# A change to a kernel

A Trainium2 kernel in raw Bass. Each change is traced through the code before it is run; then its result is given, and at the end why.

## The inputs

From the reference program:

~~~python
kernel_name = 'mk_audio_tower_d1_tok_audfeat256_r4_925321'
~~~

The reference program's inputs, by name, type and shape:

~~~text
x: float32 [128, 64, 750]
L0_tok_w: float32 [1, 64]
L0_tok_b: float32 [1]
L0_attn_w_qkv: float32 [192, 64]
L0_attn_b_qkv: float32 [192]
L0_attn_w_proj: float32 [64, 64]
L0_attn_b_proj: float32 [64]
L0_attn_scale: float32 []
L0_attn_riem_scale: float32 []
L0_attn_grassman_scale: float32 []
L0_attn_bn_gamma: float32 [24]
L0_attn_bn_beta: float32 [24]
L0_attn_bn_mean: float32 [24]
L0_attn_bn_var: float32 [24]
L0_attn_conv_w: float32 [8, 24]
L0_attn_conv_b: float32 [8]
L0_ffn_route_id: int32 [64]
L0_ffn_Wi: float32 [128, 64]
L0_ffn_bi: float32 [128]
L0_ffn_Wr: float32 [2, 16, 128, 128]
L0_ffn_br: float32 [2, 16, 128]
L0_ffn_Ws: float32 [2, 1, 128, 128]
L0_ffn_bs: float32 [2, 1, 128]
L0_ffn_Wo: float32 [64, 128]
L0_ffn_bo: float32 [64]
~~~

## The kernel

This version passes the check below. Parts that the changes do not touch are left out, as marked.

~~~python
from contextlib import ExitStack
import numpy as np
import concourse.bass as bass
import concourse.mybir as mybir
F32 = mybir.dt.float32
BF16 = mybir.dt.bfloat16
I32 = mybir.dt.int32
ALU = mybir.AluOpType
ACT = mybir.ActivationFunctionType
AX = mybir.AxisListType
B, C, T = 128, 64, 750
WIN = 8
N = (T + WIN - 1) // WIN
NP = 96
TP = N * WIN
H, D = 8, 8
PAIRS = B // 2
NT, NTAU = 6, 12
HID, EXP, LAYERS = 128, 16, 2
GP = 16
# ... lines 21 to 31 left out
    for quarter in range(4):
        mm = pe.matmul(ps_score[32 * quarter:32 * quarter + 32, 0:TP // 4], k["score_w"][:, n, :],
                       x_g[:, a, n, quarter * (TP // 4):(quarter + 1) * (TP // 4)], start=(n == 0), stop=(n == GP - 1))
    return mm
def constants(nc, p, x_g, x_in, ps_score, k):
    sem = nc.semaphore
    with ExitStack() as ctx:
# ... lines 39 to 45 left out
        mix_rows = ctx.enter_context(nc.sbuf_tensor("mix_rows", [128, 64], F32))
# ... lines 47 to 53 left out
        cols = k["cols"]
# ... lines 55 to 57 left out
        ps_t = ctx.enter_context(nc.psum_tensor("ps_t", [128, 2, 512], F32))
# ... lines 59 to 79 left out
        def _(pool):
            done = 0
            def step(ins):
                nonlocal done
                done += 1
                ins.then_inc(pool_step, 1)
                pool.wait_ge(pool_step, done)
            def diagonal(view, base, pattern, mult):
                step(pool.affine_select(out=view, in_=view, compare_op=ALU.not_equal, fill=1.0, base=base,
                                        pattern=pattern, channel_multiplier=mult))
# ... lines 90 to 107 left out
            step(pool.affine_select(out=m, in_=m, compare_op=ALU.is_ge, fill=0.0, base=0,
                                    pattern=[[-8, 16]], channel_multiplier=1))
            step(pool.affine_select(out=m, in_=m, compare_op=ALU.is_ge, fill=0.0, base=7,
                                    pattern=[[8, 16]], channel_multiplier=-1))
            m = k["pair_mask"][:]
            step(pool.affine_select(out=m, in_=m, compare_op=ALU.is_ge, fill=0.0, base=0,
                                    pattern=[[-2, PAIRS]], channel_multiplier=1))
            step(pool.affine_select(out=m, in_=m, compare_op=ALU.is_ge, fill=0.0, base=1,
                                    pattern=[[2, PAIRS]], channel_multiplier=-1))
# ... lines 117 to 123 left out
            step(pool.tensor_tensor(k["den_w"][:].rearrange("p (o d) -> p o d", o=8),
                                    k["hmask"][:].unsqueeze(2).broadcast_to([128, 8, 8]),
                                    ones[:].unsqueeze(2).broadcast_to([128, 8, 8]), ALU.mult))
        @block.vector
        def _(dve):
            done = 0
            def step(ins):
                nonlocal done
                done += 1
                ins.then_inc(dve_step, 1)
                dve.wait_ge(dve_step, done)
# ... lines 135 to 151 left out
            step(dve.tensor_tensor(k["conv_const"], k["conv_const"], dot_sum[:], ALU.add))
            step(dve.tensor_scalar(k["conv1"], k["conv1"], bn_col[:, 0, 0:1], cols[:, 6:7], ALU.mult, ALU.mult))
# ... lines 154 to 175 left out
            step(dve.tensor_tensor(route_f[:, 1, :], route_f[:, 1, :], route_f[:, 2, :], ALU.mult))
            step(dve.tensor_scalar(route_f[:, 3, :], route_f[:, 0, :], 0.0, float(EXP), ALU.max, ALU.min))
            step(dve.tensor_scalar(route_f[:, 3, :], route_f[:, 3, :], -float(EXP), None, ALU.add))
            step(dve.tensor_tensor(route_f[:, 3, :], route_f[:, 3, :], route_f[:, 1, :], ALU.mult))
            step(dve.tensor_scalar(k["route"][:, :], route_f[:, 3, :], float(EXP), None, ALU.add))
            dve.wait_ge(pool_step, marks["pool"])
            step(dve.tensor_reduce(k["delta"][:], k["delta_q"][:].rearrange("p q m -> p m q"), AX.X, ALU.add))
# ... lines 183 to 189 stand in the diff
            step(dve.tensor_reduce(k["mask4"][:], k["mask16"][:].rearrange("p (j g) -> p g j", g=4), AX.X, ALU.add))
            step(dve.tensor_tensor(mix_rows[:].rearrange("p (o m) -> p o m", o=8),
                                   conv2.unsqueeze(2).broadcast_to([128, 8, 8]),
# ... lines 193 to 199 stand in the diff
            act.wait_ge(dve_step, marks["bn"])
            act.activation(bn_rows[:, 3, :], bn_rows[:, 3, :], ACT.Sqrt).then_inc(act_step, 1)
            act.activation(bn_col[:, :, 1], bn_col[:, :, 1], ACT.Sqrt).then_inc(act_step, 1)
            act.wait_ge(pool_step, marks["pool"])
            for half in range(2):
                act.activation(k["pair_sel"][:, half].rearrange("p n (b c) -> p (n b) c", b=2),
                               row_sel[:, half, :].unsqueeze(2).broadcast_to([128, 32, C]), ACT.Copy)
        @block.tensor
        def _(pe):
# ... lines 209 to 212 left out
            mm = pe.transpose(ps_t[0:64, 1, 0:128], wi_in[:, :], k["ident"][:])
            for s in range(4):
                mm = pe.matmul(ps_t[64:128, 0, s * 128:s * 128 + 128], w_in[:, s, :], k["ident"][:], start=True, stop=True)
            mm.then_inc(pe_step, 1)
            pe.matmul(ps_t[64:128, 1, 0:128], wi_in[:, :], k["ident"][:], start=True, stop=True)
            pe.transpose(ps_t[:, 1, 128:192], wo_in[:, :], k["ident"][0:64, 0:64])
            pe.transpose(ps_t[:, 1, 192:227], bias_in[0:35, :], k["ident"][0:35, 0:35]).then_inc(pe_step, 1)
            pe.wait_ge(dve_step, marks["x"])
# ... lines 221 to 229 stand in the diff
PAD_GAP = 1e30
def load_quarter(eng, x, x_g, x_in, g, a, q):
    rows = x.rearrange("b f t -> (b f) t").rearrange("(n p) t -> p n t", p=128)
    at = g * GP + 4 * q
    eng.dma_start(x_g[:, a, 4 * q:4 * q + 4, 0:T],
                  rows[:, slice(at, at + 4) if isinstance(g, int) else bass.ds(at, 4), :]).then_inc(x_in[a][q], 16)
def pool_windows(nc, x, x_g, x_in, ps_score, tokens, k):
    sem = nc.semaphore
    HP = GP // 2
    with ExitStack() as ctx:
# ... lines 240 to 292 left out
        def parted(eng, i, a, part):
            if part == "hi":
                eng.wait_ge(s["weights_done"], i + 1)
                eng.activation(parts[0:64, a, 0, :], flat, ACT.Copy).then_inc(s["hi_done"], 1)
            if part == "rest":
                eng.wait_ge(s["hi_done"], i + 1)
                eng.tensor_tensor(rest[:], flat, parts[0:64, a, 0, :], ALU.subtract).then_inc(s["rest_done"], 1)
            if part == "mid":
                eng.wait_ge(s["rest_done"], i + 1)
                eng.activation(mid[:], rest[:], ACT.Copy).then_inc(s["mid_done"], 1)
                eng.wait_ge(s["mid_done"], i + 1)
                eng.activation(parts[64:128, a, 0, :], mid[:], ACT.Copy).then_inc(s["mid_moved"], 1)
            if part == "lo":
                eng.wait_ge(s["mid_done"], i + 1)
                eng.tensor_tensor(parts[0:64, a, 1, :], rest[:], mid[:], ALU.subtract).then_inc(s["lo_done"], 1)
        @block.scalar
        def _(act):
            def softmax(i, a, part):
                if part == 0:
                    if not (isinstance(i, int) and i == 0):
                        act.wait_ge(s["scores_done"], i)
                    for quarter in range(4):
                        rows = slice(32 * quarter, 32 * quarter + 32)
                        half, at = divmod(quarter, 2)
# ... lines 317 to 319 left out
                if part == 1:
                    act.wait_ge(s["shifted"], i + 1)
                    act.activation(soft[:], soft[:], ACT.Exp).then_inc(s["exps"], 1)
# ... lines 323 to 326 left out
            def group(g, a, twin, has_next):
                for n in range(HP):
# ... lines 329 to 331 left out
                    act.activation(halves(w_odd[:, n % 2, :]), ps_spread[:, 2:4, 0:HALF], ACT.Copy).then_inc(s["odd_out"], 1)
# ... lines 333 to 355 left out
        def _(dve):
            def softmax(i, part):
                def over(view):
                    return view.unsqueeze(2).broadcast_to([64, N // 2, WIN])
                if part == 0:
                    dve.wait_ge(s["scores_out"], i + 1)
                    dve.tensor_reduce(stat[:, 0, :], soft[:], AX.X, ALU.max).then_inc(s["maxima"], 1)
                    dve.wait_ge(s["maxima"], i + 1)
                    dve.tensor_tensor(soft[:], soft[:], over(stat[:, 0, :]), ALU.subtract).then_inc(s["shifted"], 1)
                if part == 1:
                    dve.wait_ge(s["exps"], i + 1)
                    dve.tensor_reduce(stat[:, 1, :], soft[:], AX.X, ALU.add).then_inc(s["sums_done"], 1)
                    dve.wait_ge(s["sums_done"], i + 1)
                    dve.reciprocal(stat[:, 2, :], stat[:, 1, :]).then_inc(s["inv_done"], 1)
                    dve.wait_ge(s["inv_done"], i + 1)
                    dve.tensor_tensor(soft[:], soft[:], over(stat[:, 2, :]), ALU.mult).then_inc(s["weights_done"], 1)
            def pooled(g, n, which, view):
                at = slice(g * GP + n, g * GP + n + 1) if isinstance(g, int) else bass.ds(g * GP + n, 1)
# ... lines 374 to 392 left out
def span(c, n):
    return slice(c * n, c * n + n) if isinstance(c, int) else bass.ds(c * n, n)
def staggered(eng, count, stages):
    last = max(lag for lag, _ in stages)
# ... lines 397 to 409 left out
def later(c, behind):
    return not isinstance(c, int) or c >= behind
def centre(nc, x_cm, xc, rstd_t, width, k, o_cm=None):
    sem = nc.semaphore
    tag = "c1_" if o_cm is not None else "c0_"
    with ExitStack() as ctx:
        names = "added proj_done mean_done centered squared var_done std_done rstd_done turned"
        s = {n: ctx.enter_context(sem(tag + n)) for n in names.split()}
        sq = ctx.enter_context(nc.sbuf_tensor(tag + "sq", [128, 2, CP, width], F32))
# ... lines 419 to 428 left out
        def rows(bank):
            return bank.rearrange("p (r m) -> p r m", r=CP)
        @block.tensor
        def _(pe):
# ... lines 433 to 441 left out
            def variance(c, a):
                pe.wait_ge(s["squared"], c + 1)
                for r in range(CP):
                    col = (c * CP + r) * 2
# ... lines 446 to 462 left out
        def _(dve):
            def add(c, a):
# ... lines 465 to 467 left out
            def subtract(c, a):
# ... lines 469 to 487 left out
def project(nc, xc, rstd_t, gram, v_dram, top_dram, k):
    sem = nc.semaphore
    with ExitStack() as ctx:
# ... lines 491 to 502 left out
        tok = ctx.enter_context(nc.sbuf_tensor("tok", [96, 2, CP, 2, 192], F32))
# ... lines 504 to 526 left out
        def _(pe):
            def spread(c, a):
# ... lines 529 to 538 left out
            def grams(c, a):
                pe.wait_ge(gram_out, c)
                pe.wait_ge(tok_out, CP * (c + 1))
                for r in range(CP):
                    for b in range(2):
                        for j in range(4):
                            rows = tok[0:N, a, r, b, 32 * j:32 * j + 32]
# ... lines 546 to 559 left out
        def _(dve):
# ... lines 561 to 575 left out
            def grams_out(c, a):
                dve.wait_ge(gram_done, c + 1)
                dve.tensor_tensor(own[:, a], ps_gram[:, 0:256].rearrange("p (b g e) -> p b e g", g=4, e=D),
                                  k["mask4"][:].unsqueeze(1).unsqueeze(1).broadcast_to([128, 2 * CP, D, 4]), ALU.mult).then_inc(gram_out, 1)
# ... lines 580 to 582 left out
def orthogonalise(nc, p, gram, m_t, top_dram, xn, q_cm, k_cm, k):
    sem = nc.semaphore
    KH = 2 * H
    with ExitStack() as ctx:
# ... lines 587 to 600 left out
        top = ctx.enter_context(nc.sbuf_tensor("top", [128, D, KH, D], F32))
        rows = ctx.enter_context(nc.sbuf_tensor("head_rows", [128, KH, D, D], F32))
# ... lines 603 to 617 left out
        def _(sp):
            sp.dma_start(top[:].rearrange("p n k d -> p (n k d)"), top_dram.rearrange("b m f -> b (m f)")).then_inc(top_in, 16)
# ... lines 620 to 628 left out
        def _(act):
            def queries_keys(c, a):
                for s, out in enumerate((q_cm, k_cm)):
                    act.wait_ge(qk_done, 2 * c + s + 1)
                    act.activation(out[:, span(c, CP), :], ps_turn[:, 4 + 2 * a + s, 0:CP * NP].rearrange("p (r m) -> p r m", r=CP),
                                   ACT.Identity, bias=k["qkv_bias"][:, s:s + 1]).then_inc(qk_out, 1)
            act.wait_ge(top_in, 16)
            act.activation(aug[:, :, :, 2 * D:3 * D], top[:].rearrange("p n k d -> p k d n"), ACT.Copy).then_inc(top_turned, 1)
# ... lines 637 to 639 left out
            for n, (l, lo, hi) in enumerate(EXPERT_BANKS):
                act.wait_ge(experts_done, n + 1)
                act.activation(k["ffn_w"][:, lo:hi, l, 0:HID], ps_turn[:, 4 + n % 4, 0:HID * (hi - lo)].rearrange("p (e f) -> p e f", f=HID),
                               ACT.Copy).then_inc(experts_out, 1)
# ... lines 644 to 650 left out
            def step(ins):
                count(ins)
                dve.wait_ge(dve_step, done)
# ... lines 654 to 716 left out
        def _(pe):
# ... lines 718 to 721 left out
            def queries_keys(c, a):
                if later(c, 2):
                    pe.wait_ge(qk_out, 2 * (c - 1))
                for s in range(2):
                    pe.matmul(ps_turn[:, 4 + 2 * a + s, 0:CP * NP], k["w_bd"][:, s, :], xn[:, span(c, CP), :], start=True, stop=True).then_inc(qk_done, 1)
# ... lines 727 to 745 left out
            pe.wait_ge(dve_step, marks["m"])
            for d in range(D):
                mm = pe.transpose(ps_turn[:, 2 + d // 4, 128 * (d % 4):128 * (d % 4) + 128],
                                  m_sum[:, d].rearrange("p b h e -> p (b h e)"), k["ident"][:])
                if d % 4 == 3:
                    mm.then_inc(m_turned, 1)
EXPERT_BANKS = [(l, EXP, EXP + 1) for l in range(LAYERS)] + [(l, e, e + 4) for l in range(LAYERS) for e in range(0, EXP, 4)]
# ... lines 753 to 763 stand in the diff
        def sb(name, shape):
            return ctx.enter_context(nc.sbuf_tensor(name, shape, F32))
        m_blk = sb("m_blk", [128, 2, 16, D])
        k_blk = sb("k_blk", [128, 2, NTAU, 2, 4, 8])
        k_mix = sb("k_mix", [128, 2, NTAU, H, 8])
        v_rep = sb("v_rep", [128, 2, 2, NT * C])
        v_blk = sb("v_blk", [128, 2, 2, NT, C])
        k_turn = sb("k_turn", [128, 2, NP])
        q_st = sb("q_st", [128, 2, N])
        sq = sb("sq", [128, 2, 2, NT, N])
        top = sb("row_max", [128, 2, N])
        top_o = sb("row_max_o", [N, 2, H])
# ... lines 776 to 787 stand in the diff
            with eng.Fori(1, PAIRS // 2 - 1) as twice:
                step(2 * twice, 0, True, True, True)
                step(2 * twice + 1, 1, True, True, True)
            step(PAIRS - 2, 0, True, True, True)
            step(PAIRS - 1, 1, True, True, False)
        @block.sync
        def _(sp):
            def load(i, a):
                if later(i, 2):
                    sp.wait_ge(s["keys_used"], i - 1)
                sp.dma_start(q_st[:, a, :], q_cm[:, span(i, 1), 0:N].rearrange("p i n -> p (i n)")).then_inc(q_in[a], 16)
                if later(i, 2):
                    sp.wait_ge(s["v_ready"], i - 1)
                for b in range(2):
                    src = v_dram[span(2 * i + b, 1)].rearrange("b mi (mj t) f -> mi mj (b t f)", t=NT)
                    for mi in range(2):
                        sp.dma_start(v_rep[64 * mi:64 * mi + 64, a, b, :], src[mi].unsqueeze(0).broadcast_to([8, 8, NT * C])).then_inc(v_in[a], 16)
# ... lines 805 to 810 left out
        def _(pool):
            def values(j, a, n):
                pool.wait_ge(v_in[a], 64 * n)
                if later(j, 2):
                    pool.wait_ge(s["av_done"], j - 1)
                for b in range(2):
                    vb = pool.tensor_tensor(v_blk[:, a, b].rearrange("p t (o d) -> p (t o) d", o=H),
                                            v_rep[:, a, b].rearrange("p (t o d) -> p (t o) d", o=H, t=NT),
# ... lines 819 to 837 stand in the diff
            build(1, 1, 1)
            with pool.Fori(1, PAIRS // 2) as twice:
                build(2 * twice, 0, twice)
                build(2 * twice + 1, 1, twice + 1)
            values(PAIRS - 1, 1, PAIRS // 2)
        @block.tensor
# ... lines 844 to 953 stand in the diff
            denominators(PAIRS - 1, 1, None)
        @block.scalar
        def _(act):
            def turned_out(i, a):
# ... lines 958 to 1022 stand in the diff
    sem = nc.semaphore
    with ExitStack() as ctx:
        names = ("masked rstd_done xn_done hid_done hid_out sel_done lay_done even_out odd_out "
                 "wo_done summed turned row_out")
        s = {n: ctx.enter_context(sem("f_" + n)) for n in names.split()}
        stored = [ctx.enter_context(sem(f"out_stored{a}")) for a in range(2)]
        def sb(name, shape):
            return ctx.enter_context(nc.sbuf_tensor(name, shape, F32))
# ... lines 1031 to 1035 left out
        rows = sb("rows", [N, 2, CP, 2 * C])
# ... lines 1037 to 1043 left out
        def _(sp):
            def store(c, a):
                sp.wait_ge(s["row_out"], c + 1)
                sp.dma_start(out[span(c, 2 * CP)].rearrange("b n f -> n b f"),
                             rows[:, a].rearrange("n r (b f) -> n (r b) f", b=2)).then_inc(stored[a], 16)
# ... lines 1049 to 1052 left out
        def _(pool):
            def select(c, a):
                if later(c, 2):
                    pool.wait_ge(s["rstd_done"], c - 1)
                pool.tensor_tensor(rstd_of[:, a], rstd_t[:, 0:N].unsqueeze(1).broadcast_to([128, CP, N]),
                                   k["pair_mask"][:, span(c, CP)].unsqueeze(2).broadcast_to([128, CP, N]), ALU.mult).then_inc(s["masked"], 1)
# ... lines 1059 to 1061 left out
                for r in range(CP):
                    e = pool.value_load(k["route"][0:1, span(c * CP + r, 1)], min_val=0, max_val=EXP)
                    pool.tensor_copy(w_sel[:, a, r].rearrange("p l f -> p (l f)"),
                                     k["ffn_w"][:, bass.ds(e, 1)].rearrange("p e l f -> p (e l f)")).then_inc(s["sel_done"], 1)
            staggered(pool, NCH, [(0, select)])
        @block.tensor
        def _(pe):
            def spread(c, a):
# ... lines 1070 to 1108 left out
        def _(act):
            def hidden_out(c, a):
                act.wait_ge(s["lay_done"], 2 * CP * c)
                act.wait_ge(s["hid_done"], 2 * c + 1)
                act.activation(flat(hid[:, 0, 0]), ps[:, 3, 0:W], ACT.Relu, bias=k["ffn_bias"][:, 34:35]).then_inc(s["hid_out"], 1)
            def even(c, a):
                for u in range(0, 2 * CP, 2):
# ... lines 1116 to 1119 left out
                    act.activation(hid[:, l + 1, :, r, :], ps[:, LAYER_BANKS[r], 0:2 * N].rearrange("p (b n) -> p b n", b=2), ACT.Relu,
                                   bias=w_sel[:, a, r, l, HID:HID + 1]).then_inc(s["even_out"], 1)
            def rows_out(c, a):
# ... lines 1123 to 1125 left out
                act.activation(rows[:, a].rearrange("p r f -> p (r f)"), ps[0:N, TURN_BANK, :], ACT.Copy).then_inc(s["row_out"], 1)
            staggered(act, NCH, [(1, hidden_out), (1, even), (2, rows_out)])
        @block.vector
        def _(dve):
            def hidden_out(c, a):
                dve.wait_ge(s["lay_done"], 2 * CP * c)
                dve.wait_ge(s["hid_done"], 2 * c + 2)
                dve.tensor_scalar(flat(hid[:, 0, 1]), ps[:, 7, 0:W], k["ffn_bias"][:, 34:35], 0.0, ALU.add, ALU.max).then_inc(s["hid_out"], 1)
            def residual(c, a):
                dve.wait_ge(s["wo_done"], c + 1)
                dve.wait_ge(s["turned"], c)
                dve.scalar_tensor_tensor(out=final[:], in0=ps[:, WO_BANK, 0:W].rearrange("p (r n) -> p r n", r=CP), scalar=k["out_bias"],
                                         in1=h1[:, span(c, CP), 0:N], op0=ALU.add, op1=ALU.add).then_inc(s["summed"], 1)
# ... lines 1139 to 1144 left out
            def odd(c, a):
                for u in range(1, 2 * CP, 2):
# ... lines 1147 to 1150 left out
                    dve.tensor_scalar(hid[:, l + 1, :, r, :], ps[:, LAYER_BANKS[r], 0:2 * N].rearrange("p (b n) -> p b n", b=2),
                                      w_sel[:, a, r, l, HID:HID + 1], 0.0, ALU.add, ALU.max).then_inc(s["odd_out"], 1)
            staggered(dve, NCH, [(1, hidden_out), (2, residual), (0, normed), (1, odd)])
def audio_layer(nc, p, out, debug=None):
    with ExitStack() as ctx:
        def sb(name, shape, dt=F32):
            return ctx.enter_context(nc.sbuf_tensor(name, shape, dt))
        cols = sb("cols", [128, 56])
        k = {
            "ident": sb("ident", [128, 128]), "mask4": sb("mask4", [128, 4]),
                        "mean_w": sb("mean_w", [128, 128]), "w_bd": sb("w_bd", [128, 4, 128]), "w_tok": sb("w_tok", [128, 2, 192]),
# ... lines 1162 to 1170 stand in the diff
            "route_in": sb("route_in", [1, PAIRS], I32), "route": sb("route", [1, PAIRS], I32),
        }
        tokens = sb("tokens", [128, PAIRS, NP])
        v_dram = nc.dram_tensor("v_rows", (B, 2, NP // 2, C), F32).ap()
        top_dram = nc.dram_tensor("top_rows", (B, D, 2 * C), F32).ap()
        with ExitStack() as first:
            x_g = first.enter_context(nc.sbuf_tensor("x_g", [128, 2, GP, TP], F32))
            k["score_w"] = first.enter_context(nc.sbuf_tensor("score_w", [128, GP, 32], F32))
            k["pair_sel"] = first.enter_context(nc.sbuf_tensor("pair_sel", [128, 2, GP, 128], BF16))
            ps_score = first.enter_context(nc.psum_tensor("ps_score", [128, 512], F32))
            x_in = [[first.enter_context(nc.semaphore(f"x_in{a}{q}")) for q in range(GROUP_LOADS)] for a in range(2)]
            constants(nc, p, x_g, x_in, ps_score, k)
            pool_windows(nc, p["x"], x_g, x_in, ps_score, tokens, k)
        with nc.sbuf_tensor("q_cm", [128, PAIRS, NP], F32) as q_cm, nc.sbuf_tensor("k_cm", [128, PAIRS, NP], F32) as k_cm, \
                nc.sbuf_tensor("m_t", [128, PAIRS, D], F32) as m_t, nc.sbuf_tensor("rstd_t", [128, NP], F32) as rstd_t:
            with nc.sbuf_tensor("gram", [128, B, D], F32) as gram:
                with nc.sbuf_tensor("xc", [128, PAIRS, NP], F32) as xc:
# ... lines 1188 to 1193 left out
def laid_out(given):
    g = {name.replace("L0_", "").replace("attn_", "").replace("ffn_", ""): np.asarray(a) for name, a in given.items()}
    def col(a):
# ... lines 1197 to 1217 left out
    rows = [np.tile(g["b_qkv"], 2), g["bn_gamma"], g["bn_beta"], g["bn_mean"], g["bn_var"]]
# ... lines 1219 to 1239 left out
~~~

## The check

Each version is built for the chip and then run in the instruction-level simulator with its race detector on. The run must end, and the outputs must be finite and agree with the reference within bounds. A version can fail by a data race, a semaphore race, a deadlock, NaN or inf, wrong values, a read of memory that it has not written, or a refusal by the build. The simulator fills memory that was never written with NaN and refuses most reads of bytes that still belong to an earlier tile.

## Change 1, to the kernel above

~~~diff
--- before.py
+++ after.py
@@ -183,7 +183,8 @@
             step(dve.tensor_tensor(k["hmask"][:], k["mask16"][:, 0:8], k["mask16"][:, 8:16], ALU.add))
             dve.sem_inc(heads_done, 1)
             step(dve.tensor_tensor(k["hmask4"][:], k["hmask"][:, 0:4], k["hmask"][:, 4:8], ALU.add))
-            step(dve.tensor_scalar(k["pad_col"][:], k["delta"][:, 7:8], PAD_GAP, None, ALU.mult))
+            step(dve.scalar_tensor_tensor(out=k["pad_bias"][:], in0=k["delta"][:, 7:8], scalar=-PAD_GAP, in1=k["conv_const"],
+                                          op0=ALU.mult, op1=ALU.add))
             for b in range(2):
                 step(dve.tensor_reduce(k["batch_sel"][:, 64 * b:64 * b + 1], k["ident"][:, b:128:2], AX.X, ALU.add))
                 step(dve.tensor_copy(k["batch_sel"][:, 64 * b + 1:64 * b + 64], k["batch_sel"][:, 64 * b:64 * b + 1].broadcast_to([128, 63])))
@@ -193,7 +194,7 @@
                                    k["delta"][:].unsqueeze(1).broadcast_to([128, 8, 8]), ALU.mult))
             marks["mix_rows"] = done
             dve.wait_ge(pe_step, 3)
-            step(dve.tensor_copy(k["mix_w"][:], ps_t[:, 1, 256:320]))
+            step(dve.tensor_copy(k["mix_w"][:].rearrange("p mi f -> p (mi f)"), ps_t[:, 1, 256:384]))
         @block.scalar
         def _(act):
             load_quarter(act, p["x"], x_g, x_in, 0, 0, 0)
@@ -221,9 +222,10 @@
             for n in range(GP):
                 score_pair(pe, x_g, x_in, ps_score, k, 0, n, 0)
             pe.wait_ge(dve_step, marks["mix_rows"])
-            for quarter, source in enumerate((0, 2, 1, 3)):
-                mm = pe.matmul(ps_t[32 * quarter:32 * quarter + 32, 1, 256:320], k["ident"][:, 32 * source:32 * source + 32], mix_rows[:],
-                               start=True, stop=True)
+            for mi, order in enumerate(((0, 2, 1, 3), (1, 3, 0, 2))):
+                for quarter, source in enumerate(order):
+                    mm = pe.matmul(ps_t[32 * quarter:32 * quarter + 32, 1, 256 + 64 * mi:320 + 64 * mi],
+                                   k["ident"][:, 32 * source:32 * source + 32], mix_rows[:], start=True, stop=True)
             mm.then_inc(pe_step, 1)
 GROUP_LOADS = GP // 4
 AHEAD_STEPS = 10
@@ -753,11 +755,9 @@
 DIAG_STEP = 2 + 6 * (D - 1) + 1
 def attend(nc, q_cm, k_cm, m_t, o_cm, v_dram, k):
     sem = nc.semaphore
-    N2 = 2 * N
-    A_AT, B_AT = 512 - 5 * N, 1024 - N
     with ExitStack() as ctx:
         names = ("m_ready keys_ready turned_ready mix_ready v_ready kt_done kt_out dots_done squared mixed keys_used "
-                 "shared_bank max_done max_turned max_heads max_ready max_spread shift_done sub_done exp_done av_done inv_done out_done")
+                 "shared_bank max_done max_turned max_heads max_ready max_spread max_out sub_done exp_done sum_done av_done inv_done out_done")
         s = {n: ctx.enter_context(sem(n)) for n in names.split()}
         v_in = [ctx.enter_context(sem(f"v_in{a}")) for a in range(2)]
         q_in = [ctx.enter_context(sem(f"q_in{a}")) for a in range(2)]
@@ -776,12 +776,23 @@
         top_e = sb("row_max_e", [N, 2, 2, H, 8])
         shift = sb("shift", [128, 2, N])
         prob = sb("prob", [128, 2, 2, NT, N])
+        sums = sb("sums", [128, 2, 2, N])
         inv = sb("inv", [128, N])
         ps_dot = ctx.enter_context(nc.psum_tensor("ps_dot", [128, 2, 2, 512], F32))
         ps_a = ctx.enter_context(nc.psum_tensor("ps_a", [128, 3, 512], F32))
         ps_m = ctx.enter_context(nc.psum_tensor("ps_m", [128, 512], F32))
-        AV_AT, DEN_AT, KT_AT = 256, 256 + N, 4 * N
         block = ctx.enter_context(nc.Block())
+        A_AT, B_AT = 512 - 5 * N, 1024 - N
+        AV_AT, DEN_AT = 128, 128 + N
+        MAX_B, KT_AT = N, N + 128
+        def logits(b, t):
+            if b == 0:
+                return ps_a[:, 1, 0:N] if t == 5 else ps_a[:, 0, A_AT + N * t:A_AT + N * t + N]
+            return ps_a[:, 2, N * (t - 1):N * t] if t else ps_a[:, 1, 512 - N:512]
+        def all_logits(b, pattern):
+            return bass.AP(ps_a[:].tensor, (A_AT, B_AT)[b], [[3 * 512, 128]] + pattern)
+        def max_bank(b, rows, width):
+            return ps_a[rows, 1, MAX_B:MAX_B + width] if b else ps_m[rows, 0:width]
         def steps(eng, step):
             step(0, 0, False, False, True)
             step(1, 1, True, False, True)
@@ -819,19 +830,22 @@
                                             k["vmask"][:].rearrange("p t o -> p (t o)").unsqueeze(2).broadcast_to([128, NT * H, D]), ALU.mult)
                 vb.then_inc(s["v_ready"], 1)
             def build(i, a, n):
+                if later(i, 2):
+                    pool.wait_ge(s["kt_done"], i - 1)
                 pool.tensor_tensor(m_blk[:, a], m_t[:, span(i, 1), :].broadcast_to([128, 16, D]),
                                    k["mask16"][:].unsqueeze(2).broadcast_to([128, 16, D]), ALU.mult).then_inc(s["m_ready"], 1)
+                key = k_cm[:, span(i, 1), :].rearrange("p i (mj tau) -> p (i tau) mj", tau=NTAU)
+                if later(i, 2):
+                    pool.wait_ge(s["dots_done"], 2 * (i - 1))
+                pool.tensor_tensor(k_blk[:, a, :, 0], key.unsqueeze(2).broadcast_to([128, NTAU, 4, 8]),
+                                   k["hmask4"][:].unsqueeze(1).unsqueeze(3).broadcast_to([128, NTAU, 4, 8]), ALU.mult).then_inc(s["keys_ready"], 1)
                 if later(i, 2):
                     pool.wait_ge(s["keys_used"], i - 1)
-                key = k_cm[:, span(i, 1), :].rearrange("p i (mj tau) -> p (i tau) mj", tau=NTAU)
-                def blocked(kind, view):
-                    return pool.tensor_tensor(k_blk[:, a, :, kind], view.unsqueeze(2).broadcast_to([128, NTAU, 4, 8]),
-                                              k["hmask4"][:].unsqueeze(1).unsqueeze(3).broadcast_to([128, NTAU, 4, 8]), ALU.mult)
-                blocked(0, key).then_inc(s["keys_ready"], 1)
                 pool.tensor_tensor(k_mix[:, a], key.unsqueeze(2).broadcast_to([128, NTAU, H, 8]),
                                    k["conv1"].unsqueeze(1).unsqueeze(3).broadcast_to([128, NTAU, H, 8]), ALU.mult).then_inc(s["mix_ready"], 1)
                 pool.wait_ge(s["kt_out"], i + 1)
-                blocked(1, k_turn[:, a].rearrange("p (mj tau) -> p tau mj", tau=NTAU)).then_inc(s["turned_ready"], 1)
+                pool.tensor_tensor(k_blk[:, a, :, 1], k_turn[:, a].rearrange("p (mj tau) -> p tau mj", tau=NTAU).unsqueeze(2).broadcast_to([128, NTAU, 4, 8]),
+                                   k["hmask4"][:].unsqueeze(1).unsqueeze(3).broadcast_to([128, NTAU, 4, 8]), ALU.mult).then_inc(s["turned_ready"], 1)
                 if later(i, 1):
                     values(i - 1, 1 - a, n)
             build(0, 0, 0)
@@ -844,110 +858,103 @@
         def _(pe):
             def turn_keys(i, a):
                 pe.wait_ge(s["m_ready"], i + 1)
-                if later(i, 1):
-                    pe.wait_ge(s["squared"], 3 * i - 1)
-                pe.matmul(ps_dot[:, a, 0, KT_AT:KT_AT + NP], m_blk[:, a].rearrange("p q d -> p (q d)"), k_cm[:, span(i, 1), :],
-                          start=True, stop=True).then_inc(s["kt_done"], 1)
-            def dots(i, a, g):
-                if g == 0:
+                pe.matmul(ps_a[:, 1, KT_AT:KT_AT + NP], m_blk[:, a].rearrange("p q d -> p (q d)"), k_cm[:, span(i, 1), :],
+                          start=True, stop=True, skip_group_check=True).then_inc(s["kt_done"], 1)
+            def dots(i, a, half):
+                if half == 0:
                     pe.wait_ge(q_in[a], 16 * ((i - a) // 2 + 1) if isinstance(i, int) else 8 * (i - a) + 16)
                     pe.wait_ge(s["keys_ready"], i + 1)
                     pe.wait_ge(s["turned_ready"], i + 1)
-                if later(i, 1) or g == 2:
-                    pe.wait_ge(s["squared"], 3 * i + g - 1)
-                for t2 in range(2):
+                if half or later(i, 1):
+                    pe.wait_ge(s["squared"], 2 * i + half)
+                for t3 in range(3):
                     for mi in range(2):
                         for b in range(2):
                             for hg in range(2):
                                 rows = slice(64 * b + 32 * hg, 64 * b + 32 * hg + 32)
-                                col = N * (2 * mi + t2)
-                                mm = pe.matmul(ps_dot[64 * hg:64 * hg + 64, (a + g) % 2, b, col:col + N],
-                                               k_blk[rows, a, 2 * (2 * g + t2) + mi].rearrange("p k h m -> p (k h m)"),
+                                at = 64 * (hg ^ mi)
+                                mm = pe.matmul(ps_dot[at:at + 64, b, mi, N * t3:N * t3 + N],
+                                               k_blk[rows, a, 2 * (3 * half + t3) + mi].rearrange("p k h m -> p (k h m)"),
                                                q_st[rows, a, :], start=True, stop=True)
                 mm.then_inc(s["dots_done"], 1)
-            def turn_max(prev):
-                for b in range(2):
-                    pe.wait_ge(s["max_done"], 2 * prev + b + 1)
-                    mm = pe.transpose(ps_m[0:N, 128 * b:128 * b + 128], top[:, b, :], k["ident"][:])
-                mm.then_inc(s["max_turned"], 1)
-            def spread_max(prev):
-                pe.wait_ge(s["max_ready"], prev + 1)
-                for b in range(2):
-                    mm = pe.matmul(ps_m[:, N * b:N * b + N], top_e[:, b].rearrange("n mi o m -> n (mi o m)"), k["ident"][0:N, 0:N], start=True, stop=True, is_transpose=True)
-                mm.then_inc(s["max_spread"], 1)
+            def turn_max(prev, b):
+                pe.wait_ge(s["max_done"], 2 * prev + b + 1)
+                pe.transpose(max_bank(b, slice(0, N), 128), top[:, b, :], k["ident"][:]).then_inc(s["max_turned"], 1)
+            def spread_max(prev, b):
+                pe.wait_ge(s["max_ready"], 2 * prev + b + 1)
+                pe.matmul(max_bank(b, slice(0, 128), N), top_e[:, b].rearrange("n mi o m -> n (mi o m)"), k["ident"][0:N, 0:N],
+                          start=True, stop=True, is_transpose=True).then_inc(s["max_spread"], 1)
             def attended(j, a, last):
                 pe.wait_ge(s["exp_done"], 2 * j + 2)
                 pe.wait_ge(s["v_ready"], j + 1)
-                pe.wait_ge(s["shift_done"], j + (1 if last else 2))
+                pe.wait_ge(s["max_out"], 2 * j + (2 if last else 3))
                 pe.wait_ge(s["out_done"], j)
                 for t in range(NT):
                     for b in range(2):
                         pe.matmul(ps_m[64 * b:64 * b + 64, AV_AT:AV_AT + N], v_blk[:, a, b, t, :], prob[:, a, b, t, :],
                                   start=(t == 0), stop=(t == NT - 1))
             def denominators(j, a, nxt):
+                pe.wait_ge(s["sum_done"], 2 * j + 2)
                 if nxt is not None:
                     logits_free(nxt)
-                for t in range(NT):
-                    for b in range(2):
-                        mm = pe.matmul(ps_m[64 * b:64 * b + 64, DEN_AT:DEN_AT + N], k["den_w"][:], prob[:, a, b, t, :],
-                                       start=(t == 0), stop=(t == NT - 1))
+                for b in range(2):
+                    mm = pe.matmul(ps_m[64 * b:64 * b + 64, DEN_AT:DEN_AT + N], k["den_w"][:], sums[:, a, b, :], start=True, stop=True)
                 mm.then_inc(s["av_done"], 1)
-            def logit_bank(b, t):
-                if b == 0:
-                    return ps_a[:, t // 5, A_AT + N * t - 512 * (t // 5):A_AT + N * t - 512 * (t // 5) + N]
-                return ps_a[:, 2 if t else 1, N * (t - 1) if t else 512 - N:(N * t) if t else 512]
             def logits_free(i):
                 if later(i, 1):
-                    pe.wait_ge(s["sub_done"], i)
+                    pe.wait_ge(s["sub_done"], 2 * i)
                 pe.wait_ge(s["mix_ready"], i + 1)
             def scored(a, b, t):
                 for mi in range(2):
-                    mm = pe.matmul(logit_bank(b, t)[64 * mi:64 * mi + 64], k_mix[64 * b:64 * b + 64, a, 2 * t + mi].rearrange("p o m -> p (o m)"),
+                    mm = pe.matmul(logits(b, t)[64 * mi:64 * mi + 64], k_mix[64 * b:64 * b + 64, a, 2 * t + mi].rearrange("p o m -> p (o m)"),
                                    q_st[64 * b:64 * b + 64, a, :], start=((b, t) in ((0, 0), (0, 5), (1, 1))), stop=False, skip_group_check=True)
                 return mm
-            def mixing(i, a):
-                for t in (5, 0, 1, 2, 3, 4):
-                    first = scored(a, 0, t)
-                    if t == 5:
-                        first.then_inc(s["shared_bank"], 1)
-                    else:
-                        scored(a, 1, t + 1)
+            def mixing(i, a, has_next):
+                scored(a, 0, 5).then_inc(s["shared_bank"], 1)
+                if has_next:
+                    turn_keys(i + 1, 1 - a)
+                for t in range(5):
+                    scored(a, 0, t)
+                    scored(a, 1, t + 1)
                 pe.wait_ge(s["shared_bank"], i + 1)
-                pe.wait_ge(s["squared"], 3 * i + 3)
+                if has_next:
+                    pe.wait_ge(s["kt_out"], i + 2)
+                pe.wait_ge(s["squared"], 2 * i + 2)
                 for mi in range(2):
-                    pe.matmul(ps_a[64 * mi:64 * mi + 64, 0, A_AT:512], k["mix_w"][:], sq[:, mi, 0, 0:5, :],
+                    pe.matmul(ps_a[64 * mi:64 * mi + 64, 0, A_AT:512], k["mix_w"][:, mi, :], sq[:, mi, 0, 0:5, :],
                               start=False, stop=True, skip_group_check=True)
                 scored(a, 1, 0).then_inc(s["keys_used"], 1)
                 for mi in range(2):
                     q = slice(64 * mi, 64 * mi + 64)
-                    mm = pe.matmul(bass.AP(ps_a[q].tensor, ps_a[q].offset + 512, [[3 * 512, 64], [512 - N, 2], [1, N]]), k["mix_w"][:],
+                    mm = pe.matmul(bass.AP(ps_a[q].tensor, ps_a[q].offset + 512, [[3 * 512, 64], [512 - N, 2], [1, N]]), k["mix_w"][:, mi, :],
                                    bass.AP(sq[:].tensor, sq[:, mi, 0, 5, :].offset, [[4 * NT * N, 128], [N * (NT - 5), 2], [1, N]]),
                                    start=False, stop=True, skip_group_check=True)
                 mm.then_inc(s["mixed"], 1)
                 for mi in range(2):
-                    mm = pe.matmul(ps_a[64 * mi:64 * mi + 64, 2, 0:5 * N], k["mix_w"][:], sq[:, mi, 1, 1:6, :],
+                    mm = pe.matmul(ps_a[64 * mi:64 * mi + 64, 2, 0:5 * N], k["mix_w"][:, mi, :], sq[:, mi, 1, 1:6, :],
                                    start=False, stop=True, skip_group_check=True)
                 mm.then_inc(s["mixed"], 1)
             def step(i, a, has_prev, has_prev2, has_next):
                 dots(i, a, 0)
                 if has_prev:
-                    turn_max(i - 1)
-                dots(i, a, 1)
-                if has_prev:
-                    spread_max(i - 1)
-                dots(i, a, 2)
-                if has_next:
-                    turn_keys(i + 1, 1 - a)
+                    for b in range(2):
+                        turn_max(i - 1, b)
+                    for b in range(2):
+                        spread_max(i - 1, b)
                 if has_prev2:
                     attended(i - 2, a, False)
+                dots(i, a, 1)
+                if has_prev2:
                     denominators(i - 2, a, i)
                 else:
                     logits_free(i)
-                mixing(i, a)
+                mixing(i, a, has_next)
             turn_keys(0, 0)
             steps(pe, step)
-            turn_max(PAIRS - 1)
-            spread_max(PAIRS - 1)
+            for b in range(2):
+                turn_max(PAIRS - 1, b)
+            for b in range(2):
+                spread_max(PAIRS - 1, b)
             attended(PAIRS - 2, 0, False)
             denominators(PAIRS - 2, 0, None)
             attended(PAIRS - 1, 1, True)
@@ -958,65 +965,87 @@
                 act.wait_ge(s["kt_done"], i + 1)
                 if later(i, 2):
                     act.wait_ge(s["turned_ready"], i - 1)
-                act.activation(k_turn[:, a, :], ps_dot[:, a, 0, KT_AT:KT_AT + NP], ACT.Copy).then_inc(s["kt_out"], 1)
-            def exps(prev, a):
-                act.wait_ge(s["sub_done"], prev + 1)
+                act.activation(k_turn[:, a, :], ps_a[:, 1, KT_AT:KT_AT + NP], ACT.Copy).then_inc(s["kt_out"], 1)
+            def shift_out(prev, b):
+                act.wait_ge(s["max_spread"], 2 * prev + b + 1)
+                if later(prev, 1):
+                    act.wait_ge(s["sub_done"], 2 * (prev - 1) + b + 1)
+                act.activation(shift[:, b, :], max_bank(b, slice(0, 128), N), ACT.Identity, bias=k["conv_const"]).then_inc(s["max_out"], 1)
+            def exps(prev, a, b):
+                act.wait_ge(s["sub_done"], 2 * prev + b + 1)
+                act.activation(prob[:, a, b, 0:5], prob[:, a, b, 0:5], ACT.Exp, bias=k["conv_const"])
+                act.activation(prob[:, a, b, 5], prob[:, a, b, 5], ACT.Exp, bias=k["pad_bias"][:]).then_inc(s["exp_done"], 1)
+            def squares(i, half, b):
+                act.wait_ge(s["dots_done"], 2 * i + half + 1)
+                out = act.activation(sq[:, :, b, 3 * half:3 * half + 3, :].rearrange("p mi t n -> p mi (t n)"),
+                                     ps_dot[:, b, :, 0:3 * N], ACT.Square)
+                if b:
+                    out.then_inc(s["squared"], 1)
+            def step(i, a, has_prev, has_prev2, has_next):
+                if has_prev:
+                    act.wait_ge(s["mixed"], 2 * i)
                 for b in range(2):
-                    act.activation(prob[:, a, b], prob[:, a, b], ACT.Exp, bias=k["conv_const"]).then_inc(s["exp_done"], 1)
-            def step(i, a, has_prev, has_prev2, has_next):
-                for g in range(3):
-                    if g == 0 and has_prev:
-                        act.wait_ge(s["mixed"], 2 * i)
-                    act.wait_ge(s["dots_done"], 3 * i + g + 1)
-                    act.activation(sq[:, :, :, 2 * g:2 * g + 2, :].rearrange("p mi b t n -> p b mi (t n)"),
-                                   ps_dot[:, (a + g) % 2, :, 0:4 * N].rearrange("p b (mi n) -> p b mi n", mi=2), ACT.Square).then_inc(s["squared"], 1)
+                    squares(i, 0, b)
+                    if has_prev:
+                        shift_out(i - 1, b)
+                if has_prev:
+                    exps(i - 1, 1 - a, 0)
+                for b in range(2):
+                    squares(i, 1, b)
                 if has_next:
                     turned_out(i + 1, 1 - a)
                 if has_prev:
-                    exps(i - 1, 1 - a)
+                    exps(i - 1, 1 - a, 1)
             turned_out(0, 0)
             steps(act, step)
-            exps(PAIRS - 1, 1)
+            for b in range(2):
+                shift_out(PAIRS - 1, b)
+            for b in range(2):
+                exps(PAIRS - 1, 1, b)
         @block.vector
         def _(dve):
             def maxima(prev):
-                dve.wait_ge(s["max_turned"], prev)
                 for b in range(2):
                     dve.wait_ge(s["mixed"], 2 * prev + b + 1)
-                    view = bass.AP(ps_a[:].tensor, (A_AT, B_AT)[b], [[3 * 512, 128], [1, N], [N, NT]])
-                    dve.tensor_reduce(top[:, b, :], view, AX.X, ALU.max).then_inc(s["max_done"], 1)
-                dve.wait_ge(s["max_turned"], prev + 1)
-                dve.wait_ge(s["max_spread"], prev)
-                dve.tensor_reduce(top_o[:], ps_m[0:N, 0:256].rearrange("p (b mi o m) -> p b o mi m", b=2, mi=2, o=H), AX.XY, ALU.max).then_inc(s["max_heads"], 1)
-                dve.wait_ge(s["max_heads"], prev + 1)
+                    dve.tensor_reduce(top[:, b, :], all_logits(b, [[1, N], [N, NT]]), AX.X, ALU.max).then_inc(s["max_done"], 1)
                 for b in range(2):
-                    spread = dve.tensor_copy(top_e[:, b], top_o[:, b].unsqueeze(1).unsqueeze(3).broadcast_to([N, 2, H, 8]))
-                spread.then_inc(s["max_ready"], 1)
+                    dve.wait_ge(s["max_turned"], 2 * prev + b + 1)
+                    dve.tensor_reduce(top_o[:, b, :], max_bank(b, slice(0, N), 128).rearrange("p (mi o m) -> p o mi m", mi=2, o=H),
+                                      AX.XY, ALU.max).then_inc(s["max_heads"], 1)
+                    dve.wait_ge(s["max_heads"], 2 * prev + b + 1)
+                    dve.tensor_copy(top_e[:, b], top_o[:, b].unsqueeze(1).unsqueeze(3).broadcast_to([N, 2, H, 8])).then_inc(s["max_ready"], 1)
             def shifted(prev, a):
-                dve.wait_ge(s["max_spread"], prev + 1)
-                dve.tensor_scalar(shift[:].rearrange("p b n -> p (b n)"), ps_m[:, 0:N2], k["conv_const"], None, ALU.add).then_inc(s["shift_done"], 1)
-                dve.wait_ge(s["shift_done"], prev + 1)
                 if later(prev, 2):
                     dve.wait_ge(s["av_done"], prev - 1)
-                dve.tensor_tensor(prob[:, a, :, 0:5, :], bass.AP(ps_a[:].tensor, A_AT, [[3 * 512, 128], [B_AT - A_AT, 2], [N, 5], [1, N]]),
-                                  shift[:].unsqueeze(2).broadcast_to([128, 2, 5, N]), ALU.subtract)
-                dve.scalar_tensor_tensor(out=prob[:, a, :, 5, :], in0=bass.AP(ps_a[:].tensor, A_AT + 5 * N, [[3 * 512, 128], [B_AT - A_AT, 2], [1, N]]),
-                                         scalar=k["pad_col"][:], in1=shift[:], op0=ALU.subtract, op1=ALU.subtract).then_inc(s["sub_done"], 1)
+                for b in range(2):
+                    dve.wait_ge(s["max_out"], 2 * prev + (b + 1))
+                    if b == 0:
+                        dve.wait_ge(s["max_spread"], 2 * prev + 2)
+                    dve.tensor_tensor(prob[:, a, b], all_logits(b, [[N, NT], [1, N]]), shift[:, b, :].unsqueeze(1).broadcast_to([128, NT, N]),
+                                      ALU.subtract).then_inc(s["sub_done"], 1)
             def output(j):
                 dve.wait_ge(s["av_done"], j + 1)
                 dve.reciprocal(inv[:], ps_m[:, DEN_AT:DEN_AT + N]).then_inc(s["inv_done"], 1)
                 dve.wait_ge(s["inv_done"], j + 1)
-                dve.tensor_tensor(o_cm[:, span(j, 1), 0:N].rearrange("p i n -> p (i n)"), ps_m[:, AV_AT:AV_AT + N], inv[:], ALU.mult).then_inc(s["out_done"], 1)
+                dve.tensor_tensor(o_cm[:, span(j, 1), 0:N].rearrange("p i n -> p (i n)"), ps_m[:, AV_AT:AV_AT + N], inv[:],
+                                  ALU.mult).then_inc(s["out_done"], 1)
+            def sums_of(prev, a, b):
+                dve.wait_ge(s["exp_done"], 2 * prev + b + 1)
+                dve.tensor_reduce(sums[:, a, b, :], prob[:, a, b].rearrange("p t n -> p n t"), AX.X, ALU.add).then_inc(s["sum_done"], 1)
             def step(i, a, has_prev, has_prev2, has_next):
                 if has_prev:
                     maxima(i - 1)
                     shifted(i - 1, 1 - a)
+                    sums_of(i - 1, 1 - a, 0)
                     if has_prev2:
                         output(i - 2)
+                    sums_of(i - 1, 1 - a, 1)
             steps(dve, step)
             maxima(PAIRS - 1)
             shifted(PAIRS - 1, 1)
+            sums_of(PAIRS - 1, 1, 0)
             output(PAIRS - 2)
+            sums_of(PAIRS - 1, 1, 1)
             output(PAIRS - 1)
 LAYER_BANKS = (4, 5, 1, 2)
 def feed_forward(nc, h1, xc, rstd_t, out, k):
@@ -1162,9 +1191,9 @@
             "pair_mask": sb("pair_mask", [128, PAIRS]), "batch_sel": sb("batch_sel", [128, 128]),
             "wi_bd": sb("wi_bd", [128, 2, HID]), "wo_t": sb("wo_t", [128, C]), "mask16": sb("mask16", [128, 16]),
             "delta_q": sb("delta_q", [128, 16, 8]), "delta": sb("delta", [128, 8]), "hmask": sb("hmask", [128, 8]),
-            "mix_w": sb("mix_w", [128, 64]), "cols": cols, "conv1": cols[:, 16:24], "conv_const": cols[:, 12:13],
+            "mix_w": sb("mix_w", [128, 2, 64]), "cols": cols, "conv1": cols[:, 16:24], "conv_const": cols[:, 12:13],
             "vmask": sb("vmask", [128, NT, H]), "den_w": sb("den_w", [128, 64]), "tok_bias": cols[:, 4:5],
-            "hmask4": sb("hmask4", [128, 4]), "pad_col": sb("pad_col", [128, 1]),
+            "hmask4": sb("hmask4", [128, 4]), "pad_bias": sb("pad_bias", [128, 1]),
             "qkv_bias": cols[:, 0:3], "proj_bias": cols[:, 3:4], "ln_eps": sb("ln_eps", [128, 1]),
             "bias_row": sb("bias_row", [96, 2, 192]), "out_bias": cols[:, 13:14],
             "ffn_w": sb("ffn_w", [128, EXP + 1, LAYERS, HID + 1]), "ffn_bias": sb("ffn_bias", [128, 35]),
~~~

### Trace

1. Inventory, in diff order.
 - DVE constants: `pad_col` becomes `pad_bias = delta[:,7]*-1e30 + conv_const`.
 - `mix_w` grows to [128,2,64], copied from `ps_t[:,1,256:384]`; PE fills it with eight matmuls in two row orders.
 - `attend` names: `shift_done` leaves, `max_out` and `sum_done` enter. `sums` is added. `AV_AT`=128, `DEN_AT`=222, `MAX_B`=94, `KT_AT`=222 (N=94).
 - Pool `build`: new waits on `kt_done` and `dots_done`; the `keys_used` wait moves to `k_mix`.
 - PE: `turn_keys` moves to `ps_a` bank 1 and into `mixing`; dots go in two halves; maxima are split per b; denominators come from `sums`.
 - ACT: `shift_out`, per-b `exps`, two-half `squares`. DVE: per-b maxima and subtraction, and `sums_of`.
 - `audio_layer`: shapes of `mix_w` and `pad_bias`.

2. Constants. `conv_const` is written by an earlier waited `step` on DVE, and `delta` by the reduce above the hunk, so `pad_bias` reads written bytes. The eight matmuls fill columns 256:320 and 320:384 in all four 32-partition groups. `pe_step` still gets one increment, on the last matmul, and TensorE matmuls complete in program order. The copy of 128 columns reads only written ones.

3. Does the second row order fit the dots? `at = 64 * (hg ^ mi)` swaps the two halves for mi=1, and (1,3,0,2) is (0,2,1,3) with halves swapped. They match. Column use is 3*94=282 of 512. Bank (b,mi) gets hg=0 and hg=1 in different 64-row halves, so no two row tiles share a bank and quadrant there.

4. Map of `ps_a` bank 1: (b=0,t=5) at 0:94, maxima of b=1 at 94:222, turned keys at 222:318, (b=1,t=0) at 418:512. No columns overlap. In `ps_m`, maxima take 0:128, AV 128:222, DEN 222:316. Bytes are disjoint; the written-bits of bank 1 remain to be followed.

5. Pool buffers. For trip i, `m_blk[:,a]` waits `kt_done >= i-1`, which is `turn_keys(i-2)`. `k_blk` waits `dots_done >= 2(i-1)`, both halves of pair i-2, before kind 0 and therefore before kind 1. `k_mix` waits `keys_used >= i-1`, raised on the last `scored` of pair i-2. Those reuses are ordered.

6. Can the waits lock? Middle trip i=10.
 - PE passes `dots(10,0)` at `squared` 20; `turn_max(9,b)` needs `max_done` 19 and 20, from `maxima(9)` after `mixed` 19 and 20.
 - `attended(8)` waits `max_out` 19, from `shift_out(9,0)`, which ACT issues after `squares(10,0,0)`.
 - `dots(10,1)` waits `squared` 21, raised after that; `denominators(8)` waits `sum_done` 18, from DVE's trip 9.
 - `mixing(10)` waits `kt_out` 12, from ACT's `turned_out(11)`, after `squares(10,1,b)`, which needs `dots_done` 22. Only then does ACT reach `exps(9,..,1)`, and DVE's `sums_of(9,..,1)` follows.
 No cycle appears. In trip 0, `turn_keys(0)` runs before the steps and `logits_free(0)` waits only `mix_ready` 1. In trip 63 `has_next` is false, so no key turn is expected, and the tail reaches `max_out` 128.

7. ACT and DVE on bank 1. Subtraction of b=0 reads columns 42..605 of the flat view, touching bank 1, after `max_out` 2*prev+1 and `max_spread` 2*prev+2. `shift_out(prev,1)` reads bank 1 on ACT after the same `max_spread`. Nothing orders these two reads. The Trainium skill on PSUM says two engines reading one bank and quadrant at once also collide. The overlap is possible, though it depends on timing, and whether the race detector counts two reads is not shown. It stays as a secondary suspicion.

8. `ps_m` reuse. `attended(j)` waits `max_out` 2j+3, so the b=0 maxima of pair j+1 have been read out; `output(j)` reads after `av_done` j+1; the next `turn_max` waits on a `max_done` that DVE raises after that output. This bank is ordered. `sums` is rewritten only after `shifted` has passed `av_done`, and `shift` after `sub_done` of the previous pair.

9. Written-bits of bank 1 inside `mixing(i)`. The removed PE step called `turn_keys` into `ps_dot`, outside the logit banks. Now the order is `scored(a, 0, 5).then_inc(...)`, then `turn_keys(i + 1, 1 - a)`.
 - `scored(a,0,5)` has `start` true for (0,5), so it clears bank 1, writes columns 0:94 in both 64-row halves and sets their bits.
 - `turn_keys` writes `ps_a[:, 1, 222:318]` on all 128 partitions with `start=True`. Does that clear reach columns 0:94? By the Trainium skill on PSUM, a `first_mm` matmul clears the bits of the whole 2 KiB bank over the quadrants it writes. It does: data at 0:94 remains, its bits become clear.
 - The kernel itself relies on that scope: (0,1) to (0,4) use `start=False` after (0,0) and expect cleared bits elsewhere in the bank.

10. Does any later line restore the bits at 0:94? `scored` for t=0..4 goes to banks 0 and 2. `scored(a, 1, 0)` uses columns 418:512 with start false: it overwrites there and sets its own bits. Then the `mix_w` matmul over `[512 - N, 2], [1, N]` hits columns 0:94 and 418:512 with `start=False`. At 418:512 it adds, as meant. At 0:94 the bit is clear, so it overwrites: the `k_mix`·q part of logits (b=0, t=5) is lost. `skip_group_check=True` silences a group check and changes no bits.

11. Extent. This happens in every trip with `has_next`, i=0..62, on every schedule, since PE order is fixed. Only i=63 keeps its sum. Those logits feed the maximum, exp, `sums` and AV for the b=0 row of 63 of 64 pairs. The values stay finite: the lost term merely leaves the squared-mix part. No semaphore or unwritten read is involved.

12. Weighing. The lost partial sum is certain and raises no error, so it shows as an output difference; the linear convolution term for two of twelve key positions in nearly half the batch should exceed the bounds. The read-against-read overlap of step 7 could be reported earlier as a race, but is only possible. The forecast is wrong values.

Verdict before the run: it gives wrong values (chance of passing: 5 in 100).

### Result

The version failed with a data race.

~~~text
PsumBankConflict: PSUM bank conflict (core 0): Activation READ(ps_a) and the earlier DVE READ(ps_a) both use PSUM bank 5, partitions 0-31, and nothing orders them: the earlier instruction is DVE instruction #429 and engine Activation is only synchronized with DVE instructions through #428.
Prior Instruction I-4054 : DVE TensorTensor wait:S[max_spread]>=2 out=[dt.float32@prob_set:[[2256, 128], [1, 564]]] in=[dt.float32@ps_a_set+42:[[1536, 128], [1, 564]], dt.float32@shift_set:[[188, 128], [0, 6], [1, 94]]] op=AluOpType.subtract  update:S[sub_done]++1
Current Instruction I-3876 : ACT Activation wait:S[max_spread]>=2 out=[dt.float32@shift_set+94:[[188, 128], [1, 94]]] in=[dt.float32@ps_a_set+606:[[1536, 128], [1, 94]], dt.float32@cols_set+12:[[56, 128], [1, 1]], 1, 0] func=ActivationFunctionType.Identity  update:S[max_out]++1
~~~

## Trying a fix

Step 7 found it: DVE's I-4054 (`ps_a` +42, 564 columns) and ACT's I-3876 (+606) share bank 5, both after `max_spread>=2`. The subtraction must wait for both `max_out` counts. Steps 9 and 10 name a second fault: `turn_keys` must not clear after `scored(a, 0, 5)`.

~~~diff
--- before.py
+++ after.py
@@ -860,5 +860,5 @@
                 pe.wait_ge(s["m_ready"], i + 1)
                 pe.matmul(ps_a[:, 1, KT_AT:KT_AT + NP], m_blk[:, a].rearrange("p q d -> p (q d)"), k_cm[:, span(i, 1), :],
-                          start=True, stop=True, skip_group_check=True).then_inc(s["kt_done"], 1)
+                          start=not later(i, 1), stop=True, skip_group_check=True).then_inc(s["kt_done"], 1)
             def dots(i, a, half):
                 if half == 0:
@@ -1019,5 +1019,5 @@
                     dve.wait_ge(s["av_done"], prev - 1)
                 for b in range(2):
-                    dve.wait_ge(s["max_out"], 2 * prev + (b + 1))
+                    dve.wait_ge(s["max_out"], 2 * prev + 2)
                     if b == 0:
                         dve.wait_ge(s["max_spread"], 2 * prev + 2)
~~~

Count `2 * prev + 2` puts both `shift_out` reads before either subtraction. ACT reaches the second without needing this pair's `sub_done`, so no cycle arises. Later key turns use `start=False` on columns whose bits `scored(a, 0, 5)` just cleared: they overwrite, and columns 0:94 keep their bits. Only `turn_keys(0, 0)` still clears. The main risk is another unordered access that the first report hid; a pass is likely. Chance of passing: 85 in 100.

The patched version passed the check.

The run confirms that both edits together pass; neither was run alone, so the need for `start=not later(i, 1)` rests on reading, not on a run, and the patched version was not run on a chip. The wait cures the conflict by putting the b=0 subtraction after `shift_out(prev, 1)`. "The subtraction must wait" is too strong: `shift_out(prev, 1)` could instead wait for `sub_done` `2 * prev + 1`. The `max_spread` wait is now redundant.

## Why change 1 failed

The rule comes from the Trainium skill's page on PSUM: accesses by two engines to one bank and quadrant need an order, reads included and disjoint columns too. Before the change DVE did both the shift and the subtraction, the maxima stayed in `ps_m`, and of PSUM ACT read only `ps_dot`, where the key turn also wrote. By that page an overlap on a chip raises `PSUM_COLLISION` and corrupts reads; not run.

The trace in hindsight. Step 7 found this exact pair, then demoted it: "whether the race detector counts two reads is not shown". Its own skill citation says read against read collides, and the listed failures include a data race, which is how this conflict was reported. The check needs a missing order, not an observed overlap, so "only possible" in step 12 was wrong. The pair also occurs with the first pair's subtraction, long before outputs are compared.

Steps 9 to 12 ranked the `turn_keys` clear as certain to fail. The first run stopped before outputs were compared, and the patched version removed that clear together with the conflict. These two runs neither confirm nor refute that reading. By the skill page the clear would drop that partial sum on a chip; not run.

To carry over. When a change makes one engine access a PSUM bank that another engine also touches, find what orders each pair of accesses by different engines to the same bank and quadrant, reads against reads too. Two engines waiting on the same semaphore value are not ordered with each other by those waits alone.
